# A change to a kernel

A Trainium2 kernel in raw Bass. Each change is traced through the code before it is run; then its result is given, and at the end why.

## The inputs

From the reference program:

~~~python
kernel_name = 'mk_xattn_ffn_d1_seqx_r8_f5a9f1'
~~~

The reference program's inputs, by name, type and shape:

~~~text
x: float32 [16, 256, 128]
ctx_1024: float32 [16, 64, 128]
L0_xattn_Wk: float32 [128, 128]
L0_xattn_Wv: float32 [128, 128]
L0_xattn_bv: float32 [128]
L0_xattn_Wq: float32 [128, 128]
L0_xattn_bq: float32 [128]
L0_xattn_Wo: float32 [128, 128]
L0_xattn_bo: float32 [128]
L0_ffn_Wr: float32 [128, 8]
L0_ffn_br: float32 [8]
L0_ffn_W1: float32 [8, 128, 512]
L0_ffn_b1: float32 [8, 512]
L0_ffn_g1: float32 [8, 512]
L0_ffn_be1: float32 [8, 512]
L0_ffn_W2: float32 [8, 512, 128]
L0_ffn_b2: float32 [8, 128]
L0_ffn_g2: float32 [8, 128]
L0_ffn_be2: float32 [8, 128]
~~~

## The kernel

This version passes the check below. Parts that the changes do not touch are left out, as marked.

~~~python
import concourse.bass as bass
import numpy as np
from concourse import mybir
from contextlib import ExitStack
F32, F16, BF16, U32, I32 = (mybir.dt.float32, mybir.dt.float16, mybir.dt.bfloat16, mybir.dt.uint32,
                            mybir.dt.int32)
ALU = mybir.AluOpType
ACT = mybir.ActivationFunctionType
AX = mybir.AxisListType
class Count:
    def __init__(self, sem):
        self.sem, self.n = sem, 0
# ... lines 13 to 15 left out
def build(nc, A, out):
    P = 128
    B, S, D = A["x"].shape
    KEYS = A["ctx_1024"].shape[1]
    TOKENS = B * S
    TILES = TOKENS // P
    E, _, F = A["L0_ffn_W1"].shape
    K = 2
    FC = F // P
    GT = 4
    GROUPS = TILES // GT
# ... lines 27 to 29 left out
    REGION = TOKENS + P
    SLOT_TILES = K * TOKENS // P + E - 1
    SPARE = E - 1
    TRASH = (E + SPARE) * P
    PACK = 8
    PACKS = -(-SLOT_TILES // PACK)
    AHEAD = GROUPS // 2
    WHOLE = -(-(AHEAD * GT * K * P - E * (P - 1)) // P) // PACK * PACK
    W_PACKS = WHOLE // PACK
    LEVELS = GROUPS - AHEAD + 2
    RUNS = LEVELS * E
    D_PACKS = max(W_PACKS, PACKS - W_PACKS)
# ... lines 42 to 48 left out
    with ctx:
# ... lines 50 to 53 left out
        bank = [ctx.enter_context(nc.psum_tensor(f"bank{i}", [P, 512], F32)) for i in range(8)]
# ... lines 55 to 71 left out
        onesb = sb("onesb", [P, P], BF16)
# ... lines 73 to 77 left out
        slot_at = sb("slot_at", [1, PACKS * PACK])
# ... lines 79 to 156 left out
        mask = [sb(f"mask{n}", [P, GT * E], BF16) for n in range(2)]
# ... lines 158 to 179 left out
        packed = sb("packed", [1, PACKS], U32)
        tail = sb("tail", [1, E], U32)
        NX = 11
# ... lines 183 to 195 left out
        mv2 = [sb(f"mv2_{n}", [P, 2]) for n in range(4)]
        w_ = [cx[:, n, :] for n in range(3)]
        z = [vo_all[:, n * D:(n + 1) * D] for n in range(3, 3 + NZ)]
        w2_flat = w2f[:, :, :].rearrange("p c d -> p (c d)")
        HG = GROUPS // 2
        ya = [t[:, n * GT * D:(n + 1) * GT * D].rearrange("p (i d) -> p i d", i=GT)
              for t in (w1f, w2_flat) for n in range(GROUPS)]
        ya = [ya[K * g:K * g + K] for g in range(GROUPS)]
        H = E // 2
        WK, WQ, WV, WO = (w4[:, q, :] for q in range(4))
        psX, psH, psY = bank[0:2], bank[2:5], bank[5:8]
        N_TAB = PACKS * PACK
        REGION_TILES = REGION // P
        def flat(name):
            return A[name].rearrange("e f -> (e f)")
        def row1(name):
            return A[name].rearrange("(o n) -> o n", o=1)
        def repeat(row, n):
            return row.rearrange("p (a d) -> p a d", a=1).to_broadcast([1, n, row.shape[1]])
        def cols(t, e_):
            return t[:, e_ * F:(e_ + 1) * F]
        def unit(t, n):
            return t[n % FC][:, n // FC * H * P:(n // FC + 1) * H * P].rearrange("p (e f) -> p e f", e=H)
        def unit_in(t, n):
# ... lines 220 to 226 stand in the diff
            return rs[(j + LAG1) % 4][:, 0:1]
        def sd2(j):
            return sd[(j + LAG2) % 4][:, 1:2]
        def rs2(j):
            return rs[(j + LAG2) % 4][:, 1:2]
        def rooted(p):
            return p - LAG1 + 1
        def rh_own(j, c):
            return rh[j % 3][:, 2 + c * CH:2 + c * CH + P]
        def rh_then_one(j, c):
            return rh[j % 3][:, 2 + c * CH:2 + c * CH + P + 1]
        def one_then_rh(j, c):
            return rh[j % 3][:, 1 + c * CH:1 + c * CH + P + 1]
        def rh_all(j):
            return rh[j % 3][:, 2:].rearrange("p (c n) -> p c n", c=FC)[:, :, 0:P]
        SHARE_AT = 16
        offsets_at = {SHARE_AT + 4 + 2 * g: g for g in range(2)}
        def offset_bank(g):
            if g < 2:
                return psX[g]
            return psH[(SLOT_TILES - 5 + g) % 3] if g < 5 else psY[(SLOT_TILES - 8 + g) % 3]
# ... lines 248 to 254 stand in the diff
            return bank[3 + b][:, q * (D + E):(q + 1) * (D + E)]
        def group(t, g):
            return t[:, g * GT:(g + 1) * GT, :]
        def by_place(i):
            return i % 2 * 2 + i // 2
        def per_key(t):
            return t.rearrange("p (i a) -> p i a", a=1).to_broadcast([P, GT, KEYS])
        base = bank[5][:, 64:64 + GT * E]
        rows_by = bank[5][:, 128:128 + (LEVELS - 1) * E]
        def pairs(t):
            return t.rearrange("p (b q) d -> p b q d", q=2)
        def as_row(ap, n):
            return ap.rearrange("p (a e) -> p a e", a=1).to_broadcast([ap.shape[0], n, ap.shape[1]])
        ld_wkq, ld_wv, ld_wo, ld_bq, ld_bvo, ld_br, ld_b1, ld_gb, ld_b2, ld_g2, ld_be2 = (
            signal("ld_" + n) for n in (
                "wkq", "wv", "wo", "bq", "bvo", "br", "b1", "gb", "b2", "g2", "be2"))
        ld_ctx = [signal(f"ld_ctx{h}") for h in range(2)]
        ld_x = [signal(f"ld_x{g}") for g in range(GROUPS)]
        ld_w1 = [signal(f"ld_w1_{h}") for h in range(2)]
        ld_w2 = [signal(f"ld_w2_{h}") for h in range(2)]
        s_ones, s_ident, s_zeros, s_const = (signal(n) for n in (
            "ones_ready", "ident_ready", "zeros_ready", "constants"))
        PE_SETUP = ("wr_mean", "wkq", "ctxT0", "key_col", "wo", "keys0", "key_bias0", "ctxT1", "sdT0", "wvo",
                    "values0", "key_bias1", "keys1", "gains", "sdT1", "values1", "values2")
# ... lines 279 to 292 left out
        p_xT, s_xT, p_score, s_smax, s_prob, s_norm, p_pT, s_pT, p_attn, s_var, s_x2, s_guess2, s_xt, s_hi, s_lo, \
            s_mask, p_rank, s_pos, p_base = (signal(n) for n in (
                "pe_xT", "xT", "pe_score", "nmax", "exp", "normed", "pe_pT", "pT", "pe_attn", "var2", "x2",
                "rstd2_guess", "xt", "pay_hi", "pay_lo", "mask", "pe_rank", "pos", "pe_base"))
# ... lines 297 to 301 left out
        s_diff, s_gexp, s_gated, s_gate = (signal(n) for n in ("gate_diff", "gate_exp", "gates_in_rows", "gates"))
# ... lines 303 to 311 left out
        s_tail, s_zero = signal("tails"), signal("zeroed")
        s_place, p_place, s_tab = (signal(n) for n in ("places", "pe_places", "tables"))
        p_h, s_rh, s_rl, p_y, s_hsum, s_s2, s_vv, s_std1, s_u, s_ur, s_st2, s_ag2, s_std2, s_w, \
# ... lines 315 to 320 left out
        s_word = [signal(f"words{n}") for n in range(NS)]
# ... lines 322 to 343 left out
        def pack_regs(eng, first, last):
            regs = [eng.alloc_register(f"pack{q}") for q in range(first, last)]
            eng.load(regs, packed[0:1, first:last])
            return [eng.snap(r, min_val=0, max_val=P * ((1 << (BITS * PACK)) - 1)) for r in regs]
# ... lines 348 to 350 left out
        def sync(eng):
# ... lines 352 to 380 left out
            def rows_of(regs, table, first, least, most):
                n = min(len(regs), table.shape[1] - first)
                eng.load(regs[0:n], table[0:1, first:first + n])
                return [eng.snap(r, min_val=least, max_val=most) for r in regs[0:n]]
            regs = [eng.alloc_register(f"row{n}") for n in range(2 * E)]
            rows = []
            def tile_rows(j):
                if j >= NX:
                    eng.wait_ge(p_h, j - NX + 1)
                if j % E == 0:
                    half_regs = regs[j // E % 2 * E:(j // E % 2 + 1) * E]
# ... lines 392 to 395 left out
            for g in range(GROUPS):
                if g == GROUPS - 1:
                    eng.wait_ge(p_score, GROUPS)
                    eng.wait_ge(s_tab, 1)
# ... lines 400 to 431 left out
            for j in range(NX, SLOT_TILES):
                if j == NX:
                    eng.wait_ge(s_tail, 1)
                    tails = rows_of(regs[0:E] if NX // E % 2 else regs[E:], tail[:, :], 0, 0, (E - 1) * REGION + TOKENS)
                    for e_ in range(E):
                        eng.dma_start(slots[bass.ds(tails[e_], P), :], zero_rows[:, e_, :]).then_inc(s_zero, 16)
                if j == WHOLE:
# ... lines 439 to 441 left out
                    eng.wait_ge(s_tab, 2)
# ... lines 443 to 453 left out
        def gpsimd(eng):
            eng.memset(ones[:, :], 1.0).then_inc(s_ones, 1)
            eng.wait_ge(s_ones, 1)
            eng.affine_select(out=ident[:, :], in_=ones[:, :], compare_op=ALU.is_equal, fill=0.0, base=0,
                              pattern=[[-1, P]], channel_multiplier=1).then_inc(s_ident, 1)
            eng.memset(ones16[:, :], 1.0)
            eng.memset(onesb[:, :], 1.0)
# ... lines 461 to 473 left out
            eng.iota(iota_e[:, :, :], [[0, GT], [1, E]], base=0, channel_multiplier=0,
                     allow_small_or_imprecise_dtypes=True)
            eng.iota(home_row[:, :, :, :], [[TOKENS, K], [S, B], [1, 2]], base=TRASH, channel_multiplier=2)
            eng.iota(slot_at[:, :], [[P, N_TAB]], base=0, channel_multiplier=0, allow_small_or_imprecise_dtypes=True)
            eng.iota(slot_col[:, :], [[WHOLE, 2]], base=0, channel_multiplier=1, allow_small_or_imprecise_dtypes=True)
            eng.memset(level[:, 0:E], 0.0)
            for n in range(LEVELS):
                last = n == LEVELS - 1
# ... lines 482 to 484 left out
                eng.memset(steps[:, 1, (n + 1) * E - 1:(n + 1) * E], 0.0 if last else float(1 - E))
# ... lines 486 to 489 left out
            eng.iota(region0[:, :], [[REGION, E]], base=0, channel_multiplier=0, allow_small_or_imprecise_dtypes=True)
            eng.memset(twos[:, :], 2.0).then_inc(s_ones, 1)
            eng.wait_ge(s_ones, 3)
            eng.affine_select(out=ident16[:, :], in_=ones16[:, :], compare_op=ALU.is_equal, fill=0.0, base=0,
                              pattern=[[-1, P]], channel_multiplier=1)
            for n in range(2):
                eng.affine_select(out=square_mask[n][:, 0:P], in_=ones[:, :], compare_op=ALU.is_equal, fill=0.0,
                                  base=0, pattern=[[-1, P]], channel_multiplier=1)
                eng.affine_select(out=square_mask[n][:, P + 1:], in_=twos[:, :], compare_op=ALU.is_equal, fill=0.0,
                                  base=0, pattern=[[-1, P]], channel_multiplier=1)
            eng.wait_ge(s_zeros, 1)
            eng.iota(zero_rows[:, :, 2 * D:].bitcast(U32)[:, :, 0], [[P, E + SPARE]], base=0, channel_multiplier=1)
            eng.affine_select(out=below[:, :], in_=onesb[:, :], compare_op=ALU.is_gt, fill=0.0, base=0,
                              pattern=[[1, P]], channel_multiplier=-1)
            eng.affine_select(out=not_below[:, :], in_=onesb[:, :], compare_op=ALU.is_ge, fill=0.0, base=0,
                              pattern=[[-1, P]], channel_multiplier=1)
            eng.affine_select(out=digits[:, :, :], in_=digits[:, :, :], compare_op=ALU.is_equal, fill=0.0, base=0,
                              pattern=[[-PACK, D_PACKS], [-1, PACK]], channel_multiplier=1)
            eng.affine_select(out=tri[:, :, :], in_=ones[:, 0:E * E].rearrange("p (a b) -> p a b", a=E),
                              compare_op=ALU.is_ge, fill=0.0, base=0, pattern=[[1, E], [-1, E]],
                              channel_multiplier=0).then_inc(s_const, 1)
            for n in range(2):
                c, first = (FIRST, 0) if n == 0 else (TILES - FIRST, FIRST)
                from_act(eng, f"key_bias{n}")
                for b in range(c // 2):
                    of_tile = kb[0:c, first // 2 + b:first // 2 + b + 1, :].to_broadcast([c, 2, KEYS])
                    t = eng.affine_select(out=kb_tile[n][:, 2 * b:2 * b + 2, :], in_=of_tile, compare_op=ALU.is_equal,
                                          fill=0.0, base=-2 * b, pattern=[[-1, 2], [0, KEYS]], channel_multiplier=1)
# ... lines 518 to 538 left out
            regs = [eng.alloc_register(f"word_row{n}") for n in range(2 * E)]
            rows = []
            def words(j):
                if j == 0:
                    eng.wait_ge(s_tab, 1)
                    for n in range(2):
                        eng.wait_ge(s_sc[n], scattered(AHEAD - 2 + n))
                if j == WHOLE:
                    eng.wait_ge(s_tab, 2)
                    eng.wait_ge(s_zero, 16 * (E + 1))
                    for n in range(2):
                        eng.wait_ge(s_sc[n], scattered(GROUPS - 2 + n))
                if j % E == 0:
                    half_regs = regs[j // E % 2 * E:(j // E % 2 + 1) * E]
                    table = row_tab[0:1, 0:WHOLE] if j < WHOLE else row_tab[0:1, :]
                    n = min(E, table.shape[1] - j)
                    eng.load(half_regs[0:n], table[:, j:j + n])
                    rows[:] = [eng.snap(r, min_val=0, max_val=E * REGION + (SPARE - 1) * P) for r in half_regs[0:n]]
                if j >= NW:
                    eng.wait_ge(s_ans[(j - NW) % NZ], answered(j - NW))
                eng.dma_start(words_of[:, j % NW, :], slot_words[bass.ds(rows[j % E], P), D:]).then_inc(s_word[j % NS], 16)
            for j in range(LEAD):
                words(j)
            for p in range(SLOT_TILES + 4):
                if 0 <= p - 4 < SLOT_TILES:
                    answer(p - 4)
                if p + LEAD < SLOT_TILES:
                    words(p + LEAD)
# ... lines 567 to 569 left out
        def tensor(eng):
            def mm(dst, lhsT, rhs, start=True, stop=True):
                return eng.matmul(dst, lhsT, rhs, start=start, stop=stop)
            def mm_beside(dst, lhsT, rhs, start=False):
                return eng.matmul(dst, lhsT, rhs, start=start, stop=False, skip_group_check=True)
# ... lines 575 to 635 left out
            def skip(g):
                if g >= 1:
                    eng.wait_ge(s_x2, g)
                for i in range(GT):
                    mm_beside(attn(i // 2, i % 2), xT[g % 2][:, i * P:(i + 1) * P], ident_wr[:, :], i % 2 == 0)
# ... lines 641 to 643 left out
                    eng.wait_ge(s_pT, g)
                for q in range(2):
                    t = eng.transpose(bank[2][:, q * P:(q + 1) * P], prob[:, 2 * q:2 * q + 2, :].rearrange("p b k -> p (b k)"), ident[:, :])
                t.then_inc(p_pT, 1)
            def attend(g):
                eng.wait_ge(s_pT, g + 1)
                for i in range(GT):
                    b, q = i // 2, i % 2
                    rows = slice(b * KEYS, (b + 1) * KEYS)
                    t = mm_beside(attn(b, q), pT[rows, q, :], vo[rows, g, :])
                t.then_inc(p_attn, 1)
            def base_start():
                eng.wait_ge(s_const, 1)
                from_act(eng, "key_bias1")
                mm_beside(base, ones[0:1, :], as_row(region0[0:1, :], GT), True)
            def ranks(g):
                m = mask[g % 2]
                eng.wait_ge(s_mask, g + 1)
                mm_beside(base, below[:, :], m[:, :])
                for d in range(1, GT):
                    t = mm_beside(base[:, d * E:], onesb[:, :], m[:, 0:(GT - d) * E])
                t.then_inc(p_rank, 1)
            def base_next(g):
                m = mask[g % 2]
# ... lines 668 to 674 stand in the diff
                t.then_inc(p_base, 1)
            def gains():
                eng.wait_ge(ld_gb, 32)
                from_act(eng, "values0")
                ends(p_setup, PE_SETUP, "gains", done,
                     eng.transpose(bank[6][:, 0:2 * NB], gb[:, :], ident[0:2 * NB, 0:2 * NB]))
            def totals():
                eng.wait_ge(s_ss, 2 * FC)
                eng.wait_ge(s_ss3, 1)
                eng.wait_ge(s_rows_, 1)
                mm(bank[6][:, 0:2 * FC + 1], ones[:, :], ss[:, :]).then_inc(p_tot, 1)
            def w_rows(h, part):
                first = h * H * FC
                if part == 0:
                    eng.wait_ge(ld_b2, 16)
                    eng.wait_ge(s_gm, 1)
                    eng.wait_ge(ld_w2[h], 16)
                    if h:
                        from_act(eng, "values1")
                    mm(bank[6 + h][0:2, :], second[:, :], half(b2row, h), stop=False)
                for n in range(first + part * H * FC // 2, first + (part + 1) * H * FC // 2):
                    at_d = (n // FC) % H * D
                    t = mm(bank[6 + h][0:2, at_d:at_d + D], gm[:, n, :], w2f[:, n, :], False,
                           n % (H * FC) == H * FC - 1)
                if part:
                    t.then_inc(p_rows, 1)
            def low_to(k):
                if k == 0:
                    from_act(eng, "values2")
                elif k == 1:
                    eng.wait_ge(s_rows_, 2)
                else:
                    eng.wait_ge(s_low, k - 1)
                return bank[6 + k % 2][:, :]
            def up_low(n):
                to = low_to(n)
                eng.wait_ge(s_w1h, n + 1)
                mm(to, ident_sc[0], unit_in(w1f[:, :], n), stop=False)
                mm(to, minus16, unit(w1h, n), False).then_inc(p_low, 1)
            def down_low(n):
                to = low_to(UP_BY_PE + n)
                eng.wait_ge(s_w2h, n + 1)
                mm(to, ident_sc[1], unit_in(w2_flat, n), stop=False)
                mm(to, minus16, unit(w2h, n), False).then_inc(p_low, 1)
            def places(n):
# ... lines 720 to 725 stand in the diff
            eng.wait_ge(s_ones, 1)
            eng.wait_ge(ld_wkq, 48)
            ends(p_setup, PE_SETUP, "wr_mean", done, mm(bank[6][:, 256:256 + E], ones[:, :], wr[:, :]))
            ends(p_setup, PE_SETUP, "wkq", done, mm(bank[0][:, 0:D], WK, WQ))
            eng.wait_ge(s_ident, 1)
            ctxT(0)
            eng.wait_ge(ld_bq, 16)
            ends(p_setup, PE_SETUP, "key_col", done,
                 mm(bank[1][:, 0:TILES], WK, bcol[:, 0:1].to_broadcast([P, TILES])))
            eng.wait_ge(c_wrc, 1)
            eng.wait_ge(ld_wo, 16)
            ends(p_setup, PE_SETUP, "wo", done, mm(bank[6][:, 0:D + E], WO, ident_wr[:, :]))
            eng.wait_ge(c_wkq, 1)
            keys(0)
            key_bias(0)
            xT_(0)
            ctxT(1)
            sd_rows(0)
            from_act(eng, "wo")
            eng.wait_ge(ld_wv, 16)
            mm(bank[7][:, 0:D + E], WV, woT[:, :])
            eng.wait_ge(ld_bvo, 32)
            mm(bank[7][0:1, 256:256 + D + E], bcol[:, 1:2], woT[:, :], stop=False)
            ends(p_setup, PE_SETUP, "wvo", done,
# ... lines 750 to 767 left out
            for n in range(1, GROUPS + 1):
                if n == 1:
                    keep(12)
                    ranks(0)
                if n >= 2:
                    base_next(n - 2)
                if n == 5:
                    totals()
                if n < GROUPS:
                    keep(10)
                    probT(n)
                    if 1 < n < GROUPS - 1:
                        score_bias(n + 1)
                        score_of(n + 1, range(GT // 2))
                    if n in (3, 6):
                        from_act(eng, f"values{n // 3}")
                    attend(n)
                if n == 1:
                    sd_rows(1)
                    from_act(eng, "keys1")
                if n == 2:
                    ranks(1)
                if n == 1:
                    score_bias(n + 1)
                if n < GROUPS - 1:
                    score_of(n + 1, range(GT // 2 if n > 1 else 0, GT))
                if n > 2:
# ... lines 795 to 802 stand in the diff
                    skip(n + 1)
                if n == 2:
                    values(1)
                if n == 3:
                    w_rows(0, 0)
                    w_rows(0, 1)
                if n == 4:
                    w_rows(1, 0)
                if n == 5:
                    w_rows(1, 1)
                    values(2)
                if n == 6:
                    up_low(0)
                if n == 7:
                    places(0)
                    up_low(1)
                    up_low(2)
# ... lines 820 to 830 stand in the diff
                eng.wait_ge(s_row[j % NX], 16 * (j // NX + 1))
                for c in range(FC):
                    dst = psH[j % 3][:, c * P:(c + 1) * P]
                    wh, wl = (chunk(t, j, c) for t in (w1h, w1l))
                    mm(dst, wh, hi, True, False)
                    mm(dst, wh, lo, False, False)
                    t = mm(dst, wl, hi, False, True)
                t.then_inc(p_h, 1)
            def down_hi(j):
                ps = psY[j % 3]
                eng.wait_ge(s_rh, j + 1)
                if j >= 3:
                    eng.wait_ge(s_u, j - 2)
                for c in range(FC):
                    wh, wl = (chunk(t, j, c) for t in (w2h, w2l))
                    mm_beside(ps[:, 0:D], rh_own(j, c), wh, c == 0)
                    mm_beside(ps[:, 0:D], rh_own(j, c), wl)
                    mm_beside(ps[:, D:D + P + 1], rh_own(j, c), rh_then_one(j, c))
            def down_lo(j):
                ps = psY[j % 3]
                eng.wait_ge(s_rl, j + 1)
                for c in range(FC):
                    wh = chunk(w2h, j, c)
                    mm_beside(ps[:, 0:D], rl[j % 2][:, c, :], wh)
                    t = mm_beside(ps[:, D + P:D + 2 * P + 1], rl[j % 2][:, c, :], one_then_rh(j, c))
# ... lines 856 to 858 left out
            def addresses(j):
                off[j] = column(eng, regs[j // PACK], j)
# ... lines 861 to 866 left out
                eng.wait_ge(s_share, 1)
                for g in range(0, GROUPS, 2):
                    t = eng.transpose(psX[0][0:2 * GT * E, g // 2 * P:(g // 2 + 1) * P],
                                      shares[:, 0, g:g + 2, :, :].rearrange("p g i e -> p (g i e)"), ident[:, :])
                t.then_inc(p_share, 1)
            def offset_sums(g):
                if g == 0:
                    eng.wait_ge(ld_be2, 16 * 2 * GT)
                    eng.wait_ge(s_shareT, 1)
                elif 2 <= g < 5:
                    eng.wait_ge(s_rl, SLOT_TILES - 4 + g)
                elif g >= 5:
                    eng.wait_ge(s_u, SLOT_TILES - 7 + g)
                to = offset_bank(g)[:, :]
                of = slice(g % 2 * GT * E, (g % 2 + 1) * GT * E)
                t = mm(to, partsT[of, g // 2 * P:(g // 2 + 1) * P], be2_diag[of, :], True, g < 2)
                if g >= 2:
                    t = mm(to, ident[:, :], group(x2, g)[:, :, 0:D], False, g not in FIRST_BY_PE)
                if g in FIRST_BY_PE:
                    eng.wait_ge(s_back[g], 16 * K * (GROUPS - 2))
                    t = mm(to, ident[:, :], ya[g][0], False, True)
                t.then_inc(p_off, 1)
            eng.wait_ge(s_low, UP_BY_PE)
            eng.wait_ge(s_w1l, E - UP_BY_PE)
# ... lines 891 to 896 stand in the diff
            for p in range(SLOT_TILES):
# ... lines 898 to 911 stand in the diff
                    shares_turned()
                if p in offsets_at:
                    offset_sums(offsets_at[p])
            for g in range(2, GROUPS):
                offset_sums(g)
        @block.scalar
        def scalar(eng):
            def copy(dst, src):
                return eng.activation(dst, src, ACT.Copy)
            done = []
            def setup(step, dst, src, scale=1.0):
                from_pe(eng, step)
                ends(c_setup, ACT_SETUP, step, done, eng.activation(dst, src, ACT.Copy, scale=scale))
            def ctxT(h):
                setup(f"ctxT{h}", cxT[:, h * 512:(h + 1) * 512], bank[2 + h][:, :])
            def keys(h):
                setup(f"keys{h}", kq[:, h * 512:(h + 1) * 512], bank[7 if h else 4][:, :])
            def key_bias(h):
                setup(f"key_bias{h}", kb[:, h * B // 2:(h + 1) * B // 2, :].rearrange("p b k -> p (b k)"),
                      bank[5][0:TILES, :])
            def sd_rows(n):
                setup(f"sdT{n}", sdT[n][:, :], bank[2][0:sdT[n].shape[0], 256:256 + P])
            def values(v):
                tiles = slice(3 * v, min(3 * v + 3, CTX_TILES))
# ... lines 936 to 967 left out
            def x2_copy(g):
# ... lines 969 to 972 left out
                t.then_inc(s_x2, 1)
            def xt_(g):
                eng.wait_ge(q_root2, 7 * (g + 1))
                eng.wait_ge(s_x2, g + 1)
# ... lines 977 to 1108 left out
            def relu1(j):
                eng.wait_ge(p_h, j + 1)
                if j >= 3:
                    eng.wait_ge(p_y, j - 2)
                eng.activation(rh_all(j), psH[j % 3][:, :].rearrange("p (c n) -> p c n", c=FC), ACT.Relu
                               ).then_inc(s_rh, 1)
# ... lines 1115 to 1126 left out
                eng.activation(sd1(j), vv[j % 4][:, :], ACT.Sqrt, bias=epsS[:, 0:1], scale=1.0 / F
                               ).then_inc(s_std1, 1)
            def relu2(j):
                eng.wait_ge(s_u, j + 1)
                if j >= 3:
                    eng.wait_ge(s_w, j - 2)
                eng.activation(ur[j % 3], u[j % 3], ACT.Relu).then_inc(s_ur, 1)
            def std2(j):
                eng.wait_ge(s_ag2, j + 1)
                if j >= 2:
                    eng.wait_ge(s_rs, rooted(j))
                eng.activation(sd2(j), mv2[j % 4][:, 1:2], ACT.Sqrt, bias=epsS[:, 1:2]).then_inc(s_std2, 1)
            def gate_share(j):
                eng.wait_ge(s_rs, rooted(j + LAG2))
                eng.wait_ge(s_word[j % NS], 16 * (j // NS + 1))
                eng.activation(rg[j % 4][:, :], rs2(j), ACT.Copy, scale=words_of[:, j % NW, 1:2].bitcast(F32)
                               ).then_inc(s_rg, 1)
            def scaled(j):
                eng.wait_ge(s_rg, j + 1)
                if j >= NZ:
                    eng.wait_ge(s_ans[j % NZ], answered(j - NZ))
                eng.activation(z[j % NZ], w_[j % 3], ACT.Copy, scale=rg[j % 4][:, :]).then_inc(s_z, 1)
            w_down_low(0)
            w_down(4)
# ... lines 1151 to 1160 stand in the diff
                if 0 < p and p + 1 < SLOT_TILES:
                    relu1(p + 1)
                if 0 <= p - 1 < SLOT_TILES:
                    sum_(p - 1)
                if 0 <= p - 3 < SLOT_TILES:
                    std2(p - 3)
                if 0 <= p - 4 < SLOT_TILES:
                    gate_share(p - 4)
                if 0 <= p - 2 < SLOT_TILES:
                    relu2(p - 2)
                if 0 <= p - 4 < SLOT_TILES:
                    scaled(p - 4)
                if 0 <= p - 1 < SLOT_TILES:
                    std1(p - 1)
                if p == SHARE_AT + 1:
                    share_copy()
            for g in range(GROUPS - 1):
                eng.wait_ge(s_res, g + 1)
                eng.dma_start(out_v[:, 2 * g:2 * g + 2, :, :], pairs(ya[g][1])).then_inc(s_out, 16)
        @block.vector
        def vector(eng):
            stat, root1, root2, smx, sums, tops, poss, scl, tabs, gat = (Count(q) for q in (
                q_stat, q_root1, q_root2, q_max, q_sum, q_top, q_pos, q_scale, q_tab, q_gate))
            def wkq_centred():
# ... lines 1185 to 1253 left out
            def stats2(g, scores=None):
                if scores is not None:
                    maxima(scores)
                eng.wait_ge(s_x2, g + 1)
# ... lines 1258 to 1317 left out
            def top_mask(g):
                eng.wait_ge(q_top, tops.n)
                if g >= 2:
                    eng.wait_ge(p_base, g - 1)
                eng.tensor_tensor(mask[g % 2][:, :].rearrange("p (i e) -> p i e", i=GT), oh[:, g, 0, :, :],
                                  oh[:, g, 1, :, :], ALU.add).then_inc(s_mask, 1)
            def picked(g):
                eng.wait_ge(p_rank, g + 1)
                poss.up(eng.tensor_tensor(pick[:, :, :], oh[:, g, :, :, :].rearrange("p k i e -> p k (i e)"),
                                          base.rearrange("p (a n) -> p a n", a=1).to_broadcast([P, K, GT * E]), ALU.mult))
# ... lines 1328 to 1383 left out
            def w_down_lo(n):
                eng.wait_ge(s_w2h, n + 1)
                eng.scalar_tensor_tensor(out=unit(w2l, n), in0=unit_in(w2_flat, n), scalar=sc[:, 1:2], in1=unit(w2h, n),
                                         op0=ALU.mult, op1=ALU.subtract).then_inc(s_w2l, 1)
# ... lines 1388 to 1391 left out
            def whole_tiles():
                eng.tensor_reduce(digit_of[:, :], digits[:, :, :], AX.X, ALU.add)
                eng.wait_ge(p_base, AHEAD)
# ... lines 1395 to 1397 left out
                if k == 0:
                    tabs.up(eng.tensor_scalar(nti[:, 0:E], cnti[:, 0:E], P.bit_length() - 1, None,
                                              ALU.arith_shift_right))
                if k == 1:
                    tabs.up(eng.tensor_copy(whole, nti[:, 0:E]))
                if k == 2:
                    eng.tensor_tensor(steps[:, 0, 0:E], region_step[:, 0:E], whole, ALU.subtract)
                    tabs.up(eng.tensor_tensor(ntri[:, :, :], tri[:, :, :], as_row(whole, E), ALU.mult))
                if k == 3:
                    tabs.up(eng.tensor_reduce(ends_at[:, 0:E], ntri[:, :, :], AX.X, ALU.add))
                if k == 4:
                    tabs.up(eng.tensor_scalar(ended[:, 0:E], ends_at[:, 0:E], slot_col[:, 0:1], None, ALU.is_le))
                if k == 5:
                    tabs.up(eng.tensor_tensor(added[:, :, 0:E], steps[:, :, 0:E], as_row(ended[:, 0:E], 2), ALU.mult))
                if k == 6:
                    eng.tensor_reduce(place[:, 0, :], added[:, :, 0:E], AX.X, ALU.add).then_inc(s_place, 1)
            def words(n):
                first, last = ((0, WHOLE), (WHOLE, SLOT_TILES))[n]
                q0, q1 = ((0, W_PACKS), (W_PACKS, PACKS))[n]
                eng.wait_ge(p_place, n + 1)
                eng.tensor_copy(packed[:, q0:q1], place_bank(n)[0:1, P:P + q1 - q0])
                eng.scalar_tensor_tensor(out=row_tab[:, first:last], in0=place_bank(n)[0:1, 0:last - first],
                                         scalar=float(P), in1=slot_at[:, first:last], op0=ALU.mult, op1=ALU.add
                                         ).then_inc(s_tab, 1)
# ... lines 1422 to 1427 stand in the diff
                n = (LEVELS + 1) * E
                if k == 0:
                    tabs.up(eng.tensor_scalar(nti[:, :], cnti[:, :], P.bit_length() - 1, None, ALU.arith_shift_right))
                if k == 1:
                    tabs.up(eng.tensor_copy(level[:, 2 * E:], nti[:, :]))
                if k == 2:
                    tabs.up(eng.tensor_tensor(of_two[:, :], level[:, 0:n - 1], level[:, 1:n], ALU.add))
                if k == 3:
                    eng.tensor_tensor(steps[:, 0, :], level[:, 1:1 + RUNS], level[:, E:], ALU.subtract)
                    tabs.up(eng.tensor_tensor(of_four[:, :], of_two[:, 0:n - 3], of_two[:, 2:n - 1], ALU.add))
                if k == 4:
                    eng.tensor_tensor(ends_at[:, :], of_four[:, 1:1 + RUNS], of_four[:, 5:5 + RUNS], ALU.add)
                    tabs.up(eng.tensor_tensor(steps[:, 0, :], steps[:, 0, :], region_step[:, :], ALU.add))
                if k == 5:
                    eng.tensor_scalar(steps[:, 0, RUNS - 1:], level[:, n - 1:], -1.0, float(REGION_TILES), ALU.mult, ALU.add)
                    tabs.up(eng.tensor_scalar(ended[:, :], ends_at[:, :], slot_col[:, 1:2], None, ALU.is_le))
                if k == 6:
                    tabs.up(eng.tensor_tensor(added[:, :, :], steps[:, :, :], as_row(ended[:, :], 2), ALU.mult))
                if k == 7:
                    eng.tensor_reduce(place[:, 1, :], added[:, :, :], AX.X, ALU.add).then_inc(s_place, 1)
            def gate_diff(g):
                eng.wait_ge(q_top, tops.n)
                tiles = slice(g * GT, (g + 1) * GT)
                eng.tensor_tensor(gd[:, tiles], top[:, tiles, 1], top[:, tiles, 0], ALU.subtract).then_inc(s_diff, 1)
# ... lines 1452 to 1465 left out
            def gates():
                gat.up(eng.reciprocal(gate[:, 0, :], gs[:, :]))
                eng.wait_ge(q_gate, gat.n)
                eng.tensor_tensor(gate[:, 1, :], ge_[:, :], gate[:, 0, :], ALU.mult).then_inc(s_gate, 1)
            def shares_():
                eng.wait_ge(s_gate, 1)
                for k in range(K):
                    by_expert = gate[:, k, :].rearrange("p (g i a) -> p g i a", g=GROUPS, a=1)
                    t = eng.tensor_tensor(shares[:, k, :, :, :], oh[:, :, k, :, :],
                                          by_expert.to_broadcast([P, GROUPS, GT, E]), ALU.mult)
                gat.up(t)
# ... lines 1477 to 1502 left out
            for n in range(1, GROUPS + 1):
# ... lines 1504 to 1506 left out
                    normed(n)
                if n <= 2:
                    max_(n)
                for k in range(7):
                    root2_(k, n - 1)
                    if n == 5:
                        weight_scale(k)
                    if n == GROUPS - 2:
                        whole_places(k)
                    weights(n, 3 + k)
                logits(n - 1)
                weights(n, 10)
                logits_bias(n - 1)
                weights(n, 11)
                if n == 2:
                    normed(2)
                top_max(n - 1)
                weights(n, 12)
                gate_diff(n - 1)
                top_index(n - 1)
                weights(n, 13)
                top_hot(n - 1)
                weights(n, 14)
                if n == AHEAD + 1:
# ... lines 1531 to 1536 stand in the diff
                if n == GROUPS - 1:
# ... lines 1538 to 1559 stand in the diff
            def r_lo(j):
                eng.wait_ge(s_rh, j + 1)
                if j >= 2:
                    eng.wait_ge(p_y, j - 1)
                eng.scalar_tensor_tensor(out=rl[j % 2][:, :, :], in0=psH[j % 3][:, :].rearrange("p (c n) -> p c n", c=FC),
                                         scalar=0.0, in1=rh_all(j), op0=ALU.max, op1=ALU.subtract).then_inc(s_rl, 1)
            def square_sums(j):
                eng.wait_ge(s_hsum, j + 1)
                if j >= 4:
                    eng.wait_ge(s_vv, j - 3)
                eng.tensor_tensor_reduce(squares[:, :], psY[j % 3][:, D:D + 2 * P + 1], square_mask[j % 2][:, :], 1.0, 0.0,
                                         ALU.mult, ALU.add, s2[j % 4][:, :]).then_inc(s_s2, 1)
            def columns(j):
                off[j] = column(eng, regs[j // PACK], j)
                for t in (c2, g2):
                    eng.lower_ap(t[:, bass.ds(off[j], D)])
            def affine(j):
                eng.wait_ge(s_rs, rooted(j + LAG1))
                if j >= 3:
                    eng.wait_ge(s_ur, j - 2)
                eng.scalar_tensor_tensor(out=u[j % 3], in0=psY[j % 3][:, 0:D], scalar=rs1(j),
                                         in1=c2[:, bass.ds(off[j], D)], op0=ALU.mult, op1=ALU.add).then_inc(s_u, 1)
            def bstats2(j):
                eng.wait_ge(s_ur, j + 1)
                eng.bn_stats(st2[j % 4][:, :], ur[j % 3]).then_inc(s_st2, 1)
            def aggr2(j):
                eng.wait_ge(s_st2, j + 1)
                if j >= 4:
                    eng.wait_ge(s_std2, j - 3)
                eng.bn_aggr(mv2[j % 4][:, :], st2[j % 4][:, :]).then_inc(s_ag2, 1)
            def gained(j):
                eng.wait_ge(s_ag2, j + 1)
                if j >= 3:
                    eng.wait_ge(s_z, j - 2)
                eng.scalar_tensor_tensor(out=w_[j % 3], in0=ur[j % 3], scalar=mv2[j % 4][:, 0:1],
                                         in1=g2[:, bass.ds(off[j], D)], op0=ALU.subtract, op1=ALU.mult).then_inc(s_w, 1)
            def roots(p):
                if p - LAG1 < SLOT_TILES:
                    eng.wait_ge(s_std1, p - LAG1 + 1)
                if p >= LAG2:
                    eng.wait_ge(s_std2, p - LAG2 + 1)
                if p >= LAG2 + 4:
                    eng.wait_ge(s_z, p - LAG2 - 3)
                eng.reciprocal(rs[p % 4][:, :], sd[p % 4][:, :]).then_inc(s_rs, 1)
            for p in range(SLOT_TILES + LAG2):
# ... lines 1605 to 1624 stand in the diff
                if p >= LAG1:
                    roots(p)
                if 0 <= p - 3 < SLOT_TILES:
                    aggr2(p - 3)
                if 0 <= p - 2 < SLOT_TILES:
                    affine(p - 2)
                if 0 <= p - 1 < SLOT_TILES:
                    square_sums(p - 1)
                if 0 <= p - 3 < SLOT_TILES:
                    gained(p - 3)
                if 0 <= p - 2 < SLOT_TILES:
                    bstats2(p - 2)
            res = Count(q_res)
            at = {}
            def loaded(g, k):
                eng.wait_ge(s_back[g], 16 * (K * (GROUPS - 2) if g < GROUPS - 2 else k + 1))
            def with_first(g):
                eng.wait_ge(p_off, g + 1)
                loaded(g, 0 if g == GROUPS - 1 else 1)
                with_sums = offset_bank(g)[:, :].rearrange("p (i d) -> p i d", i=GT)
                if g < 2:
                    eng.wait_ge(q_res, at[g])
                    with_sums = group(x2, g)[:, :, 0:D]
                res.up(eng.tensor_tensor(ya[g][0], with_sums, ya[g][0], ALU.add))
# ... lines 1649 to 1695 left out
~~~

## The check

Each version is built for the chip and then run in the instruction-level simulator with its race detector on. The run must end, and the outputs must be finite and agree with the reference within bounds. A version can fail by a data race, a semaphore race, a deadlock, NaN or inf, wrong values, a read of memory that it has not written, or a refusal by the build. The simulator fills memory that was never written with NaN and refuses most reads of bytes that still belong to an earlier tile.

## Change 1, to the kernel above

~~~diff
--- before.py
+++ after.py
@@ -220,7 +220,7 @@
             return t.rearrange("p (e c f) -> p e c f", e=E, c=FC)[:, n // FC * H:(n // FC + 1) * H, n % FC, :]
         def of_chunk(t, c):
             return t.rearrange("p (e c f) -> p e c f", e=E, c=FC)[:, :, c, :]
-        LAG1, LAG2, TAB_AT = 2, 4, 2
+        LAG1, LAG2 = 2, 4
         def sd1(j):
             return sd[(j + LAG1) % 4][:, 0:1]
         def rs1(j):
@@ -248,7 +248,7 @@
         def group_done(g):
             return (max(g + 1, AHEAD) * GT * K * P + E * (P - 1)) // P
         def place_bank(n):
-            return bank[0] if n == 0 else psH[(TAB_AT + 2) % 3]
+            return bank[0] if n == 0 else bank[4]
         def half(t, h):
             return t[:, h * H * D:(h + 1) * H * D]
         def attn(b, q):
@@ -668,7 +668,13 @@
                 eng.wait_ge(s_pos, g + 1)
                 mm_beside(base, not_below[:, :], m[:, :])
                 for d in range(1, GT):
-                    mm_beside(base[:, 0:(GT - d) * E], onesb[:, :], m[:, d * E:])
+                    t = mm_beside(base[:, 0:(GT - d) * E], onesb[:, :], m[:, d * E:])
+                if g == GROUPS - 1:
+                    t.then_inc(p_base, 1)
+                else:
+                    rows_next(g)
+            def rows_next(g):
+                m = mask[g % 2]
                 n = max(g + 1 - AHEAD, 0)
                 for i in range(GT):
                     t = mm_beside(rows_by[:, n * E:], onesb[:, :], as_row(m[:, i * E:(i + 1) * E], LEVELS - 1 - n))
@@ -720,6 +726,8 @@
                 eng.wait_ge(s_place, n + 1)
                 if n == 0:
                     eng.wait_ge(s_xT, GROUPS)
+                else:
+                    eng.wait_ge(s_x2, GROUPS)
                 to, c = place_bank(n), (WHOLE, N_TAB - WHOLE)[n]
                 mm(to[0:1, 0:c], place[0:c, n, 0:1], ident[0:c, 0:c])
                 mm(to[0:1, P:P + c // PACK], place[0:c, n, 1:2], digit_of[0:c, 0:c // PACK]).then_inc(p_place, 1)
@@ -795,8 +803,12 @@
                     if n == GROUPS:
                         down_low(0)
                         down_low(1)
+                        eng.wait_ge(s_tab, 1)
+                        regs = pack_regs(eng, 0, W_PACKS)
                     keep(10)
                     ranks(n - 1)
+                    if n == GROUPS:
+                        rows_next(n - 1)
                 if n < GROUPS - 2:
                     xT_(n + 2)
                 if n < GROUPS - 1:
@@ -820,11 +832,9 @@
             down_low(2)
             base_next(GROUPS - 1)
             down_low(3)
-            eng.wait_ge(s_tab, 1)
+            places(1)
             eng.wait_ge(s_prob, GROUPS)
             eng.wait_ge(s_pT, GROUPS)
-            eng.wait_ge(s_x2, GROUPS)
-            regs = pack_regs(eng, 0, W_PACKS)
             off = {}
             def up(j):
                 hi, lo = (xsT[j % NX][:, n, :] for n in range(2))
@@ -891,6 +901,8 @@
             for j in range(2):
                 addresses(j)
                 up(j)
+            eng.wait_ge(s_tab, 2)
+            regs += pack_regs(eng, W_PACKS, PACKS)
             eng.wait_ge(s_low, UP_BY_PE + DOWN_BY_PE)
             eng.wait_ge(s_w2l, E - DOWN_BY_PE)
             eng.wait_ge(s_tail, 1)
@@ -898,14 +910,7 @@
                 down_hi(p)
                 if p + 2 < SLOT_TILES:
                     addresses(p + 2)
-                if p == TAB_AT:
-                    eng.wait_ge(s_rl, p)
-                    places(1)
                 down_lo(p)
-                if p == TAB_AT:
-                    eng.wait_ge(s_tab, 2)
-                if p == TAB_AT + 1:
-                    regs += pack_regs(eng, W_PACKS, PACKS)
                 if p + 2 < SLOT_TILES:
                     up(p + 2)
                 if p == SHARE_AT:
@@ -1151,10 +1156,10 @@
             w_down_low(1)
             w_down(5)
             w_down(6)
-            relu1(0)
             w_down(7)
             w_down_low(2)
             w_down_low(3)
+            relu1(0)
             relu1(1)
             eng.activation(y1[:, 0:1], ones[:, 0:1], ACT.Sqrt)
             for p in range(SLOT_TILES + LAG2):
@@ -1422,6 +1427,8 @@
             def counts():
                 eng.wait_ge(p_base, GROUPS)
                 tabs.up(eng.tensor_scalar(cnti[:, :], rows_by, float(P - 1), None, ALU.add))
+            def tails():
+                eng.wait_ge(p_base, GROUPS + 1)
                 eng.tensor_copy(tail[:, :], base[0:1, 0:E]).then_inc(s_tail, 1)
             def rest_places(k):
                 eng.wait_ge(q_tab, tabs.n)
@@ -1531,6 +1538,9 @@
                     whole_tiles()
                 weights(n, 15)
                 top_mask(n - 1)
+                last = n == GROUPS
+                if last:
+                    counts()
                 if n == 1:
                     normed(1)
                     root1_(1)
@@ -1538,22 +1548,37 @@
                     words(0)
                 pay_lo(n - 1)
                 weights(n, 16)
+                if last:
+                    rest_places(0)
                 gate_rows(n - 1, 0)
                 weights(n, 17)
+                if last:
+                    rest_places(1)
                 picked(n - 1)
                 gate_rows(n - 1, 1)
                 weights(n, 18)
+                if last:
+                    rest_places(2)
                 pos_(n - 1)
                 weights(n, 19)
+                if last:
+                    rest_places(3)
                 gate_rows(n - 1, 2)
                 weights(n, 20)
                 weights(n, 21)
                 if n == 1:
                     gains()
+            gates()
+            rest_places(4)
+            rest_places(5)
+            rest_places(6)
+            rest_places(7)
             w_down_lo(4)
-            counts()
-            for n in range(5, E):
-                w_down_lo(n)
+            words(1)
+            w_down_lo(5)
+            tails()
+            w_down_lo(6)
+            w_down_lo(7)
             eng.wait_ge(ld_g2, 16)
             eng.wait_ge(s_c2, 1)
             off = {}
@@ -1605,20 +1630,10 @@
                 if p < SLOT_TILES:
                     r_lo(p)
                 if p == 0:
-                    regs = pack_regs(eng, 0, W_PACKS)
-                    for k in range(4):
-                        rest_places(k)
+                    eng.wait_ge(s_tab, 2)
+                    regs = pack_regs(eng, 0, PACKS)
+                    shares_()
                 if p == 1:
-                    for k in range(4, 8):
-                        rest_places(k)
-                if p == TAB_AT:
-                    words(1)
-                if p == TAB_AT + 2:
-                    regs += pack_regs(eng, W_PACKS, PACKS)
-                    gates()
-                if p == TAB_AT + 4:
-                    shares_()
-                if p == TAB_AT + 5:
                     shares_added()
                 if 0 <= p - 2 < SLOT_TILES:
                     columns(p - 2)
~~~

### Trace

1. The hunks, in order.
- TAB_AT leaves the LAG line.
- `place_bank(1)` goes from `psH[(2+2)%3]` = bank[3] to bank[4].
- `base_next` is split. The rows_by matmuls become `rows_next(g)`, and for the last group the base matmuls carry their own p_base increment.
- `places(1)` gains a wait on s_x2.
- In the PE loop at n == GROUPS, the s_tab wait and first `pack_regs` move before `ranks`, and `rows_next(n - 1)` follows it.
- After the loop, `places(1)` replaces the s_tab and s_x2 waits and the register load.
- After `up(0)` and `up(1)`, PE waits s_tab 2 and loads the remaining pack registers. The TAB_AT code leaves the slot loop.
- ACT moves `relu1(0)` behind `w_down_low(3)`.
- DVE splits `tails` from `counts`, puts `counts` and `rest_places(0..3)` in trip GROUPS, and puts `gates`, `rest_places(4..7)`, `words(1)` and `tails` after the loop.
- In the DVE slot loop, p = 0 loads all pack registers and runs `shares_`; p = 1 runs `shares_added`.

2. Sizes. `places(0)` at n == 7 fits `whole_places` at n == GROUPS-2 = 6, followed by `words(0)` at GROUPS-1, so GROUPS = 8. With E = 8: TILES = 32, AHEAD = 4, SLOT_TILES = 71, PACKS = 9, WHOLE = 24, W_PACKS = 3, LEVELS = 6, RUNS = 48, N_TAB = 72.

3. p_base by hand. `base_next(0)` to `base_next(6)` each end in `rows_next`, whose last line is `t.then_inc(p_base, 1)`, giving 7. `base_next(6)` runs at the head of PE trip 8. `rows_next(7)` after `ranks(7)` gives 8, and `base_next(7)` after the loop gives 9 through its new branch. `counts` waits for GROUPS = 8, so it has the last rows_by. `tails` waits for 9, so it has the final base. `top_mask(g)` waits g-1, which still covers both the base and rows reads of mask[g%2]. All increments come from PE in program order. The counts agree.

4. Does taking rows_by before base change values? `rows_next(7)` has n = 4 and writes rows_by[:, 32:] with one block of 8 columns, outside base (64:96 against 128:168). It reads mask[1], for which `ranks(7)` waited s_mask 8. No matmul here uses start=True, so no bits are cleared. The sums are the same.

5. Bank 5 has two engines on it. Can `counts` read rows_by while PE writes bank 5? The next PE write there is `base_next(7)`, which opens with `eng.wait_ge(s_pos, g + 1)` = 8. `pos_(7)` comes after `counts` on DVE, a strict FIFO, so that write is held. Can `picked(7)` read base while `rows_next(7)` writes the bank? `picked(7)` follows `counts`, which waited for p_base 8, the end of `rows_next(7)`. `tails` reads after 9; the next writer is `down_hi(0)` in psY[0], behind the kept `eng.wait_ge(s_tail, 1)`. There is no collision in bank 5.

6. Bank 4 is the new home of the second table. Its previous user is attn, since `bank[3 + b]` with b = 1 is bank 4, drained by `x2_copy`. `places(1)` now waits `s_x2, GROUPS`, so those reads are over. The matmuls write columns 0:48 and 128:134; the second start clears bits but not data. `words(1)` reads after p_place 2. The next writer is `up(2)` into psH[2], at p = 0. Before the slot loop PE waits `s_tab, 2`, which `words(1)` raises on its second read of the bank, after the packed copy. `up(0)` and `up(1)` use banks 2 and 3. The removed `s_rl` wait protected bank 3 as table space, which is no longer used so. The moved s_x2 wait still stands before `up(1)`, because `places(1)` precedes it. Bank 4 is ordered on both sides.

7. Is there a waiting cycle around trip 8? `counts` needs `ranks(7)` and `rows_next(7)`. PE first needs `base_next(6)` (s_pos 7, DVE trip 7), down_low(0) and down_low(1), and s_tab 1. s_tab 1 comes from `words(0)` in DVE trip 7, answering `places(0)` in PE trip 7. `ranks(7)` needs s_mask 8 from `top_mask(7)`, just before `counts`. The down_low steps wait on s_w2h and s_low; the printed `w_down` and `w_down_low` calls are on ACT. Previously DVE could run pay_lo(7), gate_rows(7,0) and weights(8,16..17) before blocking on p_rank 8. Now it blocks ahead of them. Whether ACT needs one of those before raising s_low 3 lies in omitted lines. The printed lines show no such edge.

8. After the loops. DVE: `gates`, `rest_places(4..7)`, then `w_down_lo(4)` needs s_w2h 5, then `words(1)` needs p_place 2. PE: down_low(2) needs s_low 4, `base_next(7)` needs s_pos 8 from inside the DVE loop, down_low(3) needs s_low 5, `places(1)` needs s_place 2 from rest_places(7). ACT supplies w_down_low(0), w_down(4), w_down_low(1) and so on without needing tables. w_down_low(3) needs PE's down_low(3), which is before `up(0)`, and `relu1(0)` comes next. Then PE waits s_tab 2, and DVE needs nothing from `up` for it. Every chain ends.

9. rest_places hazards. Each k begins `eng.wait_ge(q_tab, tabs.n)`. `counts` raises tabs before k = 0. k = 3 and 4 issue an uncounted op first and a counted one second; FIFO plus the wait on the second covers the first. k = 5 rewrites the last column of steps after waiting for k = 4's addition. k = 7 writes place[:, 1, :] and raises s_place to 2. The scratch shared with whole_places was finished at n = 6 behind waits. This chain is sound.

10. Registers. PE binds regs at n == 8, before `addresses(0)`, and extends it before the slot loop, where regs[3] is first needed for slot 24. The early load reads packed[0:3] after s_tab 1, while `words(1)` writes packed[3:9]; the bytes are disjoint. DVE loads all nine after its own s_tab 2, and `columns` first needs them at p = 2. One load of nine registers exceeds the printed groups (3, 6, 8); the Trainium skill does not say whether a limit exists.

11. `gates` moved up. Its reciprocal reads gs without a printed wait, and now follows gate_rows(7,2) and two weights steps closely. The vector page says that back-to-back DVE order alone does not make a read-after-write safe. The three-step gate_rows is omitted, so whether its later steps already wait on the gs write cannot be seen. gate itself is guarded by q_gate, and `shares_` by `s_gate, 1`. The p = 1 body of `shares_added` is also omitted; its consumer runs at p = 16 behind s_share.

12. Names. TAB_AT has no surviving printed use. `tails`, `rows_next` and `last` are defined before use.

13. Weighing. No printed line yields a fault. Residual risks are the unseen gs ordering, the nine-register load and an unseen ACT dependency in trip 8. The riskiest new access is `words(1)` reading bank 4 next to PE's `up(2)`, closed by PE's `eng.wait_ge(s_tab, 2)` before the slot loop, with `eng.wait_ge(s_x2, GROUPS)` on the other side. The forecast is a pass.

Verdict before the run: it passes the check (chance of passing: 77 in 100).

### Result

The version passed the check. It also gave the right result on a Trainium2 chip.

## Why change 1 passed

A near version failed with a data race:

~~~text
RaceCondition: Single-core race (core 0)
READ(packed) without proper synchronization with prior op WRITE(packed) which is DVE instruction #465, but this READ is only synchronized with DVE instructions through #463.
Prior Instruction I-10863 : DVE TensorCopy wait:S[pe_places]>=2 out=[dt.uint32@packed_set+3:[[9, 1], [1, 6]]] in=[dt.float32@bank4_set+128:[[512, 1], [1, 6]]] 
Current Instruction I-10877 : DVE TensorLoad out=[R[DVE_pack0], R[DVE_pack1], R[DVE_pack2], R[DVE_pack3], R[DVE_pack4], R[DVE_pack5], R[DVE_pack6], R[DVE_pack7], R[DVE_pack8]] in=[dt.uint32@packed_set:[[9, 1], [1, 9]]] 
~~~

From that version to this one:

~~~diff
--- before.py
+++ after.py
@@ -1631,4 +1631,5 @@
                     r_lo(p)
                 if p == 0:
+                    eng.wait_ge(s_tab, 2)
                     regs = pack_regs(eng, 0, PACKS)
                     shares_()
~~~

The tightest place is the register load at p = 0 on the Vector queue. `words(1)` writes packed[3:9] with an uncounted `tensor_copy`; the `scalar_tensor_tensor` after it does `.then_inc(s_tab, 1)`. `pack_regs(eng, 0, PACKS)` then reads packed[0:9] into registers on the same engine.

The rule: issue order on one engine does not make a write visible to a later register load. The message applies it to this pair; the Trainium skill's vector page says the pipeline drain does not make a same-engine read-after-write safe and that AWS's compiler treats one as needing a semaphore, and its PSUM page that sequencer instructions wait only for earlier ones to be dispatched. `eng.wait_ge(s_tab, 2)` supplies the order.

The near version lacks only that line. Its message names the copy I-10863 (#465, `packed_set+3`, six words) and the nine-register load I-10877, synchronized only through #463.

The kernel before the change needed no such line: its second load came at p = 4, behind `r_lo(4)`, hence `relu1(4)` and `up(4)`, which PE issued after its own `eng.wait_ge(s_tab, 2)`. Now `r_lo(0)` depends on `up(0)`, which PE issues before that wait, so the chain no longer covers the load. The near version on a chip: not run.

The trace in hindsight. The forecast was right. Step 10 decided it: "DVE loads all nine after its own s_tab 2" is the exact order the near version lacks, though it does not say that `r_lo(0)` does not give it as `r_lo(4)` did before, and step 13 ranks the bank 4 read as riskier. 

Steps 7 and 11 left doubts on omitted lines: ACT dependencies in trip 8, the gs write before `gates`, and the body of `shares_added`. The simulator pass shows no deadlock and no reported race there; the chip result was right. The nine-register load of step 10 builds, and I-10877 shows it.

To carry over. When a register load is moved earlier on the engine that wrote its source, check whether the indirect chain of waits that ordered it still runs through the write; if not, a wait on a semaphore raised by that write or by a later compute instruction of that engine, or an explicit drain, must stand before the load.
